# A change to a kernel

A Trainium2 kernel in Tile. Each change is traced through the code before it is run; then its result is given, and at the end why.

## The inputs

From the reference program:

~~~python
kernel_name = 'mk_cond_seq_d1_seqx_r2_8b4419'
_drawn_inputs = setup_inputs
def setup_inputs(seed: int=0):
    np.random.seed(seed)
    _w = jnp.asarray
    def _rec_inputs():
        import jax
        import jax.numpy as jnp
        _rk = jax.random.key(seed)
        x = -0.0003929 + 0.9999 * jax.random.normal(jax.random.fold_in(_rk, 1), (4, 1024, 512), jnp.float32)
        _lenS = 1024 - jax.random.randint(jax.random.fold_in(_rk, 7), (4,), 0, max(1, 1024 // 4) + 1, jnp.int32)
        _lenS2 = 1024 - jax.random.randint(jax.random.fold_in(_rk, 8), (4,), 0, max(1, 1024 // 4) + 1, jnp.int32)
        cond_256 = -0.0209273 + 1.04763 * jax.random.normal(jax.random.fold_in(_rk, 11), (4, 128), jnp.float32)
        return (x, cond_256)
    x, cond_256 = _rec_inputs()
    def _L0_cond_setup():
        import jax, jax.numpy as jnp
        import numpy as np
        EPS = 1e-06
        def act_quant(x):
            scale = 127.0 / jnp.clip(jnp.max(jnp.abs(x), axis=-1, keepdims=True), 1e-05, None)
            return jnp.clip(jnp.round(x * scale), -128.0, 127.0) / scale
        def weight_quant(w):
            scale = 1.0 / jnp.clip(jnp.mean(jnp.abs(w)), 1e-05, None)
            return jnp.clip(jnp.round(w * scale), -1.0, 1.0) / scale
        key = jax.random.key(seed)
        k0, k1, k2, k3, k4 = jax.random.split(key, 5)
        B, S, D, FF, C = (4, 2048, 512, 2048, 128)
        return {'x': jax.random.normal(k0, (B, S, D), jnp.float32), 'cond': jax.random.normal(k1, (B, C), jnp.float32), 'norm_w': jax.random.normal(k2, (D, C), jnp.float32) * 0.02, 'up_w': jax.random.normal(k3, (2 * FF, D), jnp.float32) * 0.02, 'down_w': jax.random.normal(k4, (D, FF), jnp.float32) * 0.02}
    _L0_cond_all = _L0_cond_setup()
    _L0_cond_in = {k: v for k, v in _L0_cond_all.items() if k in ('norm_w', 'up_w', 'down_w')}
    del _L0_cond_all
    return {'x': x, 'cond_256': cond_256, 'L0_cond_norm_w': _L0_cond_in['norm_w'], 'L0_cond_up_w': _L0_cond_in['up_w'], 'L0_cond_down_w': _L0_cond_in['down_w']}
def setup_inputs(seed=0):
    import zlib
    import numpy as np
    out = dict(_drawn_inputs(seed))
    spreads = {}
    factors = {}
    for name, (base, spread) in spreads.items():
        noise = np.random.default_rng([zlib.crc32(name.encode()), seed]).standard_normal(out[name].shape)
        drawn = base * np.exp(spread * noise) if base else spread * noise
        out[name] = jnp.asarray(drawn.astype(out[name].dtype))
    for name, factor in factors.items():
        out[name] = (out[name] * factor).astype(out[name].dtype)
    return out
~~~

## The kernel

This version passes the check below. Parts that the changes do not touch are left out, as marked.

~~~python
from contextlib import ExitStack
from itertools import islice, zip_longest
import concourse.bass as bass
import concourse.tile as tile
from concourse import bass_isa, mybir
from concourse.masks import make_identity
from concourse._compat import with_exitstack
F32 = mybir.dt.float32
F16 = mybir.dt.float16
BF16 = mybir.dt.bfloat16
F8 = mybir.dt.float8e4
I32 = mybir.dt.int32
# ... lines 13 to 16 left out
P = 128
# ... lines 18 to 20 left out
W_UP = 2.0**12
# ... lines 22 to 39 left out
):
    nc = tc.nc
    PE, ACT, DVE, POOL, SP = nc.tensor, nc.scalar, nc.vector, nc.gpsimd, nc.sync
    B, S, D = x.shape
    C = cond.shape[1]
    FF = down_w.shape[1]
    TOK = 512
    HALF = D // 2
    NA = TOK // P
    NK = D // P
    NJ = FF // P
    xf = x.flatten_outer_dims()
    of = out.flatten_outer_dims()
    xv = xf.rearrange("(b h a r) d -> b a r h d", b=B, h=2, a=NA)
    cpool = ctx.enter_context(tc.tile_pool(name="const", bufs=1))
    sm = ctx.enter_context(tc.tile_pool(name="small", bufs=2))
    wpool = ctx.enter_context(tc.tile_pool(name="work", bufs=2))
    psum = ctx.enter_context(tc.tile_pool(name="psum", bufs=2, space=PSUM))
    ident = cpool.tile([P, P], F32, name="ident")
    neghalf = cpool.tile([P, 4], F32, name="neghalf")
    DVE.memset(neghalf, -0.5)
    undo = cpool.tile([P, 8], F32, name="undo")
    undo_up = undo[:, :2]
    DVE.memset(undo_up, 1.0 / W_UP)
# ... lines 64 to 66 left out
    DVE.memset(w_pow[:, :, 1], 0.5 * 2.0**-100 / W_UP)
    unmagic = cpool.tile([P, 1], F32, name="unmagic")
    DVE.memset(unmagic, -MAGIC)
    one = cpool.tile([P, 2], F32, name="one")
    one, down_x = one[:, 0:1], one[:, 1:2]
    DVE.memset(one, 1.0)
    DVE.memset(down_x, 1.0 / X_UP)
    ones = one.to_broadcast([P, P])
    R = cpool.tile([P, 2, NA * 2048], F32, name="R")
# ... lines 76 to 80 left out
    SXY = cpool.tile([P, 2, 7, 2, HALF], F16, name="SXY")
    s_dram = tc.dram_tile([NJ, P, 7 * 2 * HALF], F16, name="s_dram")
    col, row = H[:, 8, 0, :32], H[:, 8, 0, 32:64]
    DVE.memset(col[:, 0:1], 0.0)
    for n in (1, 2, 4, 8, 16):
        DVE.tensor_scalar(col[:, n : 2 * n], col[:, :n], float(n), None, ALU.add)
    DVE.transpose(row, col)
    DVE.memset(ident, 0.0)
    for n in range(0, P, 32):
        c = slice(n, n + 32)
        DVE.tensor_tensor(ident[c, c], row[c], col[c], ALU.is_equal)
    warm = H[:, 9, 0].bitcast(F16)[:, :TOK]
    DVE.memset(warm, 0.0)
    am_dram = tc.dram_tile([B, 2 * TOK], F32, name="am_dram")
    rows_dram = tc.dram_tile([NK * B, P], F32, name="rows_dram")
    def t_view(b):
        v = R[:, b % 2].bitcast(F16)[:, : NA * C_ALL * 2 * HALF]
        return v.rearrange("p (a c l k t) -> p a c l k t", a=NA, c=C_ALL, l=2, k=2)
    def q_view(b):
        v = R[:, b % 2].bitcast(BF16)
        return v.rearrange("p (a h j t) -> p a h j t", a=NA, h=2, j=NJ)
    def m_view(b, h):
        return R[:, b % 2, M_AT + TOK * h : M_AT + TOK * (h + 1)]
    XP = R[:, 0, 0:4096].bitcast(F16)
    XP = XP.rearrange("p (l k t) -> p l k t", l=2, k=NK)
    S_more = R[:, 0, 4096 : 4096 + 7 * HALF].bitcast(F16).rearrange(
        "p (c w f) -> p c w f", c=7, w=2
    )
    A21 = R[:, 0, 6144 : 6144 + 768].bitcast(F16).rearrange("p (n w f) -> p n w f", n=3, w=2)
    FAST = NJ - 11
    T0 = wd.bitcast(F16).rearrange("p a b c d -> p (a b c d)")
    T0 = T0.rearrange("p (c l k t) -> p c l k t", c=4, l=2, k=2)
    KEPT = 3
    TURNED = range(NJ - KEPT, NJ)
    LATER = [NJ - 2, NJ - 1, NJ - 3, *range(NJ - KEPT)]
    def block(g):
        return g if g < NJ else LATER[g % NJ]
    def s_tile(g):
        if NJ <= g < NJ + KEPT:
            return s_tile(block(g))
        if g >= NJ:
            return SXY[:, (g + 1) % 2]
        return S_more if g % 3 == 2 else SXY[:, g % 3]
    def h_slots(g, n=1):
        s = g % NSLOT
        return H[:, s : s + n]
    def pow2_floor(t):
        ti = t.bitcast(I32)
        m = emask[: t.shape[0], : t.shape[-1]]
        DVE.tensor_tensor(ti, ti, m, ALU.bitwise_and)
    def bank(tag, bufs, shape=None, name=None):
        return psum.tile(shape or [P, TOK], F32, name=name or tag, tag=tag, bufs=bufs)
    def po_bank(name, shape=None):
        return bank("po", 3, shape, name)
    scT5 = cpool.tile([P, NK + 1, B], F32, name="scT")
    scT = scT5[:, :NK]
    DVE.memset(scT5[:, NK], 1e-30)
    dx = cpool.tile([P, B], F32, name="dx")
# ... lines 139 to 144 stand in the diff
    def cond_turn():
        pt = bank("E", 2, name="pc_t")
        PE.transpose(pt[:, :B], cn, ident[:B, :B])
        ACT.copy(cT, pt[:, :B])
    def weight_turn():
        pt = bank("E", 2, name="nw_t")
# ... lines 151 to 165 stand in the diff
            mx, v.rearrange("p k b -> p b k"), AX.X, ALU.max, apply_absolute_value=True
        )
        return mx
    def cond_over(mx, b0, b1, tag):
        pm = bank(tag, {"po": 3}.get(tag, 2), [B, P], f"pm_{b0}")[: b1 - b0]
        PE.transpose(pm, mx, ident)
        return pm
    def cond_range_steps(pm, b0, b1):
        n = b1 - b0
        dg = sm.tile([B, B], F32, name=f"dg_{b0}", tag="dg")[:n, :n]
        yield dg
        d4 = sm.tile([B, 1], F32, name=f"d4_{b0}", tag="d4")[:n]
        DVE.tensor_reduce(d4, pm, AX.X, ALU.max)
        yield
        pow2_floor(d4)
        yield
        DVE.tensor_scalar(dg, ident[:n, :n], d4, 1.0 / X_UP, ALU.mult, ALU.mult)
# ... lines 183 to 194 stand in the diff
        in_turn(steps)
        return dg
    def cond_spread(dg, b0, b1, tag):
        n = b1 - b0
        pd = bank(tag, {"po": 3}.get(tag, 2), [P, B], f"pd_{b0}")[:, :n]
        PE.matmul(pd, ones[:n, :], dg, start=True, stop=True)
# ... lines 201 to 208 stand in the diff
        PE.transpose(pr, scT.rearrange("p k b -> p (k b)"), ident)
        return pr
    def cond_rows_copy(pr):
        rows = sm.tile([NK * B, P], F32, name="rows", bufs=1)
        DVE.tensor_copy(rows, pr)
        return rows
    def cond_load_scale(b):
        sc = wpool.tile([P, D], F32, name=f"sc_{b}", tag="sc", bufs=1)
        SP.dma_start(
            out=sc.rearrange("p (k q) -> p k q", k=NK),
            in_=rows_dram.rearrange("(k b) q -> b k q", b=B)[b].partition_broadcast(P),
        )
        return sc
    def cond_bring(b, sc):
        DVE.tensor_scalar(sc, sc, ux[:, b : b + 1], None, ALU.mult)
    sw = cpool.tile([P, NJ, 2], F32, name="sw")
    sg0 = sm.tile([P, NJ, 2], F32, name="sg_0", tag="sg")
    up_v = up_w.rearrange("(t j p) d -> j p t d", t=2, p=P)
    W_SLOT = {1: 12, 2: 13, 0: 14}
    W_EARLY = {3: 11, 4: 6, 5: 7, 6: 9, 7: 10, 8: 11}
    ROW_SLOT = {2: 16, 3: 8, 4: 15, 5: 16}
    iv = {}
    pw = {}
    W_HERE = {9: 3584, 10: 4608, 11: 5632, 12: 7168}
    def wn(j):
        if j in W_HERE:
            return R[:, 1, W_HERE[j] : W_HERE[j] + 2 * D].rearrange("p (t d) -> p t d", t=2)
        return H[:, W_EARLY.get(j, W_SLOT[j % 3])]
    sf = H[:, 17].rearrange("p t (n f) -> p (t n) f", n=2)
    def w_load(j, ts=(1, 0)):
        if j > 2:
            SP.dma_start(out=wn(j), in_=up_v[j])
            return
        for t in ts:
            SP.dma_start(out=wn(j)[:, t], in_=up_v[j][:, t])
    BY_SUM = 3
    def row_place(j):
        return H[:, ROW_SLOT.get(j, 15 + j % 2)]
    def w_largest(j, t0=0, t1=2):
        t = slice(t0, t1)
        am = sm.tile([P, 2], F32, name=f"wam_{j}_{t0}", tag="wam")[:, t]
        if j >= BY_SUM:
            for n in range(2):
                jk = row_place(j).bitcast(F16)[:, n, :D]
                ACT.activation(
                    jk, wn(j)[:, n], AF.Abs, scale=0.5 / W_UP, accum_out=am[:, n : n + 1]
                )
# ... lines 256 to 261 stand in the diff
            DVE.tensor_tensor(w_pow[:, :, 0].bitcast(I32), am.bitcast(I32), emask, ALU.bitwise_and)
            yield
            DVE.tensor_reduce(sw[:, j], w_pow, AX.X, ALU.max)
        else:
            pow2_floor(am)
            yield
            DVE.scalar_tensor_tensor(sw[:, j, t], am, 2.0**-100, undo_up[:, t], ALU.max, ALU.mult)
        yield
        if j not in iv:
            iv[j] = sm.tile([P, 2], F32, name=f"iv_{j}", tag="iv", bufs=3)
        DVE.reciprocal(iv[j][:, t], sw[:, j, t])
    def in_turn(*steps):
        for _ in zip_longest(*steps):
            pass
    def w_factor(j, am, t0=0, t1=2):
        in_turn(w_factor_steps(j, am, t0, t1))
    def w_range(j, t0=0, t1=2):
        w_factor(j, w_largest(j, t0, t1), t0, t1)
    def w_gain(j):
        if j < 3:
            DVE.tensor_tensor(sg0[:, j, :], sw[:, j, :], dx[:, 0:1].to_broadcast([P, 2]), ALU.mult)
        elif j % 2 == 0 or j == NJ - 1:
            c = slice(j - 1, j + 1)
            ACT.activation(sg0[:, c], sw[:, c], AF.Copy, scale=dx[:, 0:1])
    ROWS = 2
    LATE = 6
    def w_scale(j, ts=(1, 0), eng=None):
        eng = eng or (ACT if j >= ROWS else POOL)
        for t in ts:
            w, r = wn(j)[:, t], iv[j][:, t : t + 1]
            if eng is ACT:
                ACT.activation(w, w, AF.Copy, scale=r)
            else:
                eng.tensor_scalar(w, w, r, 1.0, ALU.mult, ALU.mult)
    def w_turn(j, banks=None, ts=(1, 0)):
        if j not in pw:
            pw[j] = banks or [po_bank(f"pw_{j}_{t}") for t in (1, 0)]
        for t in ts:
            n = 1 - t
            for k in range(NK):
                PE.transpose(
                    pw[j][n][:, k * P : (k + 1) * P], wn(j)[:, t, k * P : (k + 1) * P], ident
                )
# ... lines 305 to 307 left out
    def w_split(j):
        c = slice(int(j >= FAST), 4)
        n = row_place(j).bitcast(F16).rearrange("p t (n w f) -> p (t n) w f", n=2, w=2)
        return n[:, c], wn(j).rearrange("p t (n f) -> p (t n) f", n=2)[:, c]
# ... lines 312 to 317 left out
    def w_rows_turn(j):
        n, _ = w_split(j)
        SP.dma_start_transpose(
# ... lines 321 to 339 left out
    def s_sum(j, n, eng=POOL):
        v = wn(j).rearrange("p t (n f) -> p t n f", n=2)
        a11, a12, a21, a22 = v[:, 1, 0], v[:, 1, 1], v[:, 0, 0], v[:, 0, 1]
        o, m, l, op = (
            (0, a21, a22, ALU.add), (2, a11, a21, ALU.subtract),
# ... lines 345 to 348 left out
    def s_parts(j):
        if j >= FAST:
            if j not in s_rows:
                s_rows[j] = [
                    wpool.tile([P, 2, 2, HALF], F16, name=f"s_rows_{j}_{n}", tag="xr") for n in range(2)
# ... lines 354 to 361 left out
    def s_low(j, n, eng=POOL):
        s, f = s_parts(j)[n]
        eng.tensor_tensor(s[:, :, 1], f, s[:, :, 0], ALU.subtract)
    def s_spill(j, n):
# ... lines 366 to 374 left out
        SP.dma_start(
# ... lines 376 to 378 left out
    def s_turn(j, n):
        SP.dma_start_transpose(
# ... lines 381 to 383 left out
    def s_load(g, c0, c1, turn=False):
        s, d = s_tile(g)[:, c0:c1], s_dram[block(g), :, c0 * 2 * HALF : c1 * 2 * HALF]
        if turn and block(g) not in TURNED:
            SP.dma_start_transpose(s.rearrange("p c w (k f) -> p (c w k) f", k=2), d)
        else:
            SP.dma_start(out=s.rearrange("p c w f -> p (c w f)"), in_=d)
# ... lines 390 to 398 left out
    wsum = cpool.tile([P, 2 * NK], F32, name="wsum")
    HF = FF // 2
    ND = 2 * NK
    D_HERE = 6
    dn = {}
    tn = {}
    def d_part(n):
        if n in (6, 7) and n not in dn:
            return R[:, 1, (n - 6) * HF : (n - 5) * HF]
# ... lines 408 to 410 left out
    def d_load(n):
        c, u, _ = d_at(n)
        SP.dma_start(out=d_part(n), in_=down_w[c * P : (c + 1) * P, u * HF : (u + 1) * HF])
    def d_sum(n):
        jk = wpool.tile([P, HF], BF16, name=f"djk_{n}", tag="gm" if n >= D_HERE else "sc", bufs=1)
        ACT.activation(jk, d_part(n), AF.Abs, accum_out=wsum[:, n : n + 1])
    def d_total():
        DVE.tensor_reduce(wmean, wsum, AX.X, ALU.add)
        POOL.partition_all_reduce(wmean, wmean, P, bass_isa.ReduceOp.add)
    def d_mean():
        DVE.tensor_scalar(wmean, wmean, 1.0 / (D * FF), 1e-5, ALU.mult, ALU.max)
        DVE.reciprocal(wsc, wmean)
    D_WD = {3: 2, 4: 1, 5: 3}
    def d_fetch(n):
# ... lines 425 to 427 left out
        else:
            tag = {0: "xn", 1: "xt", 2: "nx", 6: "xn", 7: "nx"}[n]
            dn[n] = wpool.tile([P, HF], F32, name=f"dn_{n}", tag=tag, bufs=1)
# ... lines 431 to 449 left out
    def rsqrt(ssq, rs, eng=POOL):
        eng.tensor_scalar(ssq, ssq, 1.0 / D, EPS, ALU.mult, ALU.add)
        POOL.tensor_tensor(rs, ssq, neghalf[:, : rs.shape[-1]], ALU.pow)
    class Tokens:
        def __init__(self, b, a, at=None, nx_at=None):
            self.b, self.a = b, a
            if at is None:
                if b == 1 and a % 2:
                    v = wpool.tile([P, 2 * TOK], F32, name=f"xa_{b}_{a}", tag="am", bufs=1)
                    self.xn = v.rearrange("p (h d) -> p h d", h=2)
                else:
                    self.xn = wpool.tile([P, 2, D], F32, name=f"xn_{b}_{a}", tag="xn", bufs=1)
                self.xt = wpool.tile([P, 4, HALF], F32, name=f"xt_{b}_{a}", tag="xt", bufs=1)
# ... lines 463 to 468 left out
        def load(self):
            SP.dma_start(out=self.xn, in_=xv[self.b, self.a])
        def square(self, h):
            b, a = self.b, self.a
            if self.ssq is None:
                self.ssq = sm.tile([P, 2], F32, name=f"ssq_{b}_{a}", tag="ssq")
            jk = self.xt.rearrange("p (h n) d -> p h (n d)", h=2)
            ACT.activation(
                jk[:, h], self.xn[:, h], AF.Square, accum_out=self.ssq[:, h : h + 1]
            )
        def root(self):
            self.rs = sm.tile([P, 2], F32, name=f"rs_{self.b}_{self.a}", tag="rs")
            rsqrt(self.ssq, self.rs)
        def norm(self):
            self.square(0)
            self.square(1)
            self.root()
        def scale(self, sc, h):
            xn, r = self.xn[:, h], self.rs[:, h : h + 1]
            if self.b == 1:
                DVE.scalar_tensor_tensor(xn, xn, r, sc, ALU.mult, ALU.mult)
            else:
                ACT.activation(xn, xn, AF.Copy, scale=r)
                POOL.tensor_tensor(xn, xn, sc, ALU.mult)
        def sum(self, n, eng=POOL):
# ... lines 494 to 496 left out
            o, m, l, op = (
                (3, b22, b12, ALU.subtract), (1, b12, b11, ALU.subtract),
                (2, xt[:, 3], b11, ALU.add), (0, b21, xt[:, 2], ALU.subtract),
            )[n]
            eng.tensor_tensor(xt[:, o], m, l, op)
        def scale_and_sum(self, sc):
            for h in range(2):
                self.scale(sc, h)
# ... lines 505 to 513 left out
        def place(self):
            if self.nx_at is None and self.b == 1 and self.a:
                self.nx = toks[0].nx
            elif self.nx_at is None:
                self.nx = wpool.tile(
                    [P, C_ALL, 2, HALF], F16, name=f"nx_{self.b}_{self.a}", tag="nx", bufs=1
                )
            else:
                v = h_slots(self.nx_at, 2).bitcast(F16).rearrange("p s h t -> p (s h t)")
# ... lines 523 to 533 left out
        def turn(self, part=None):
            c = slice(0, C_ALL) if part is None else (slice(0, 2), slice(2, 3), slice(3, 7))[part]
            SP.dma_start_transpose(
# ... lines 537 to 550 left out
    def product(c, g, ps, start, stop):
        s = s_tile(g)[:, PLACE[c]]
        s = s.rearrange("p w (k f) -> p w k f", k=2)
        o = ps.rearrange("p (a t) -> p a t", t=P)
        for n, (w, l, k) in enumerate(TERMS):
            PE.matmul(
# ... lines 557 to 560 left out
    def plain(j, t, h, ps):
# ... lines 562 to 564 left out
        terms = [(w, 1 - w, k) for k in range(NK) for w in (1, 0)]
        high = [(0, 0, k) for k in range(NK)]
        terms = high + terms if j < 2 else terms + high
        for n, (w, l, k) in enumerate(terms):
            PE.matmul(
                ps, a[k // 2][:, w, k % 2, :], XP[:, l, k, h * TOK : (h + 1) * TOK],
# ... lines 571 to 573 left out
    def t0_whole(m, k0, h, eng=DVE):
        v = XP[:, :, k0 : k0 + 2, h * TOK : (h + 1) * TOK]
        eng.tensor_tensor(TMP[m], v[:, 0], v[:, 1], ALU.add)
# ... lines 577 to 583 left out
    def gains(b):
        sg[b] = sm.tile([P, NJ, 2], F32, name=f"sg_{b}", tag="sg")
        DVE.tensor_scalar(sg[b], sw, dx[:, b : b + 1], None, ALU.mult)
    def gain(g, t):
        return sg[g // NJ][:, block(g), t : t + 1]
    def h_half(g, h):
        if g >= NJ and g % NJ in (2, 3):
            g ^= 1
        return h_slots(g)[:, 0, h]
    def nothing():
        pass
    WHOLE = 4
    halves = {}
    def half_gate(j, h):
        tag = ("po", 3) if j == WHOLE else ("A", 2) if h or j == 1 else ("B", 1)
        halves[j, h] = [bank(*tag, name=f"pg_{j}_{h}")]
        plain(j, 1, h, halves[j, h][0])
    def half_gelu(j, h):
        t1 = wpool.tile([P, TOK], F32, name=f"g_{j}_{h}", tag="t1")
        ACT.activation(t1, halves[j, h][0], AF.Gelu, scale=gain(j, 1))
        halves[j, h].append(t1)
    def half_value(j, h):
        tag = ("po", 3) if j == WHOLE and not h else ("E", 2)
        halves[j, h].append(bank(*tag, name=f"pv_{j}_{h}"))
        plain(j, 0, h, halves[j, h][-1])
    def half_out(j, h):
        _, t1, pv = halves.pop((j, h))
        DVE.scalar_tensor_tensor(h_half(j, h), pv, gain(j, 0), t1, ALU.mult, ALU.mult)
# ... lines 612 to 619 stand in the diff
            if n in between:
                between[n]()
            a = [gate[:, 0], gate[:, 1]] if t else [a21, a22]
            a = a[k // 2].rearrange("p w (k f) -> p w k f", k=2)
            PE.matmul(
                ps[t], a[:, w, k % 2, :], XP[:, l, k, :TOK],
                start=w + l + k == 0, stop=l == 1 and k == NK - 1,
            )
        t1 = wpool.tile([P, TOK], F32, name="g_0_0", tag="t1")
        ACT.activation(t1, ps[1], AF.Gelu, scale=gain(0, 1))
        DVE.scalar_tensor_tensor(h_half(0, 0), ps[0], gain(0, 0), t1, ALU.mult, ALU.mult)
    live = {}
    class Slot:
        def __init__(self, g):
            self.g = g
        def first(self):
            self.A = bank("A", 2, name=f"A_{self.g}")
            product(0, self.g, self.A, True, True)
        def first_copy(self):
            self.B = bank("B", 1, name=f"B_{self.g}")
            ACT.copy(self.B, self.A)
        def fourth(self):
            self.E = bank("E", 2, name=f"E_{self.g}")
            product(4, self.g, self.E, True, True)
        def fourth_copy(self):
            self.v = wpool.tile([P, TOK], F32, name=f"v_{self.g}", tag="v")
            ACT.copy(self.v, self.E)
        def fifth(self):
            product(5, self.g, self.A, False, True)
        def fifth_copy(self):
            self.t2 = wpool.tile([P, TOK], F32, name=f"t2_{self.g}", tag="t2")
            ACT.copy(self.t2, self.A)
        def second(self):
            product(1, self.g, self.B, False, True)
        def second_gelu(self):
            self.t1 = wpool.tile([P, TOK], F32, name=f"t1_{self.g}", tag="t1")
            ACT.activation(self.t1, self.B, AF.Gelu, scale=gain(self.g, 1))
        def third(self):
            product(3, self.g, self.A, False, True)
        def third_out(self):
            DVE.scalar_tensor_tensor(
                h_half(self.g, 0), self.A, gain(self.g, 0), self.t1, ALU.mult, ALU.mult
            )
        def gate(self):
            product(2, self.g, self.E, False, True)
        def gate_sum(self):
            DVE.tensor_tensor(self.t2, self.E, self.t2, ALU.add)
        def gate_gelu(self):
            ACT.activation(self.t2, self.t2, AF.Gelu, scale=gain(self.g, 1))
        def value(self):
            product(6, self.g, self.A, False, True)
        def value_sum(self):
            DVE.tensor_tensor(self.v, self.A, self.v, ALU.add)
        def value_out(self):
            DVE.scalar_tensor_tensor(
                h_half(self.g, 1), self.v, gain(self.g, 0), self.t2, ALU.mult, ALU.mult
# ... lines 676 to 678 left out
    ):
# ... lines 680 to 699 left out
        prev.gate_sum()
# ... lines 701 to 709 left out
    def pair_max(b, i, h):
# ... lines 711 to 715 left out
        def largest():
            gm.append(wpool.tile([P, TOK], F32, name=f"gm_{b}_{i}_{h}", tag="gm", bufs=1))
            DVE.tensor_reduce(gm[0], v, AX.X, ALU.max, apply_absolute_value=True)
        return [largest, lambda: DVE.tensor_tensor(m, m, gm[0], ALU.max)]
    ready = sm.tile([P, 1], F32, name="ready", bufs=1)
    DVE.memset(ready, 0.0)
    def get_ready():
        POOL.partition_all_reduce(ready, ready, P, bass_isa.ReduceOp.max)
    def am_tile(b):
        return wpool.tile([P, 2 * TOK], F32, name=f"am_{b}", tag="am", bufs=1)
    def token_max(b, h, am):
        c = slice(h * TOK, (h + 1) * TOK)
        POOL.partition_all_reduce(am[:, c], m_view(b, h), P, bass_isa.ReduceOp.max)
    def token_scale(h, am):
        c = slice(h * TOK, (h + 1) * TOK)
        yield 0.5, lambda: DVE.tensor_scalar(
            am[:, c], am[:, c], 1e-5, 1.0 / 127.0, ALU.max, ALU.mult
        )
        def part(n):
            c = slice(n * P, (n + 1) * P)
            return lambda: DVE.reciprocal(am[:, c], am[:, c])
        for n in range(h * NA, (h + 1) * NA):
            yield 0.9, part(n)
    FOLD = 16
    def token_row(h, am):
        few = sm.tile([P, TOK // FOLD], F32, name=f"few_{h}", tag="few")[:FOLD]
        v = am[0:1, h * TOK : (h + 1) * TOK]
        SP.dma_start(out=few, in_=v.rearrange("o (p n) -> o p n", p=FOLD))
        return few
    def token_fold(h, few):
        row = wpool.tile([P, TOK], F32, name=f"row_{h}", tag="gm", bufs=1)[0:1]
        DVE.tensor_scalar(few, few, 1e-5, 1.0 / 127.0, ALU.max, ALU.mult)
        DVE.reciprocal(few, few)
        SP.dma_start(out=row.rearrange("o (p n) -> o p n", p=FOLD), in_=few)
        return row
    def token_spread(b, h, row, am):
        c = slice(h * TOK, (h + 1) * TOK)
        POOL.partition_broadcast(am[:, c], row, P)
        SP.dma_start(out=am_dram[b : b + 1, c], in_=row)
    def token_turn(b, am, h0=0, h1=2):
        c = slice(h0 * TOK, h1 * TOK)
        SP.dma_start(out=am_dram[b : b + 1, c], in_=am[0:1, c])
    def token_undo(b, dq, h0=0, h1=2):
        n = slice(h0 * NA, h1 * NA)
        v = am_dram[b : b + 1, h0 * TOK : h1 * TOK].rearrange("o (n p) -> p (o n)", p=P)
        SP.dma_start(out=dq[:, n], in_=v)
        def bring():
            DVE.reciprocal(dq[:, n], dq[:, n])
            DVE.tensor_scalar(dq[:, n], dq[:, n], wmean, None, ALU.mult)
# ... lines 765 to 771 left out
    def quant_scale(b, i, h, s):
        v, _ = grid_of(b, i, h)
        r = s[:, h * TOK : (h + 1) * TOK].rearrange("p (o t) -> p o t", o=1)
        DVE.tensor_tensor(v, v, r.to_broadcast([P, 2, TOK]), ALU.mult)
    def quant_round(b, i, h):
        v, q = grid_of(b, i, h)
        DVE.tensor_scalar(q, by_tile(v), MAGIC, MAGIC, ALU.add, ALU.subtract)
    def quant_up(b, i, h):
        v, _ = grid_of(b, i, h)
        ACT.activation(v, v, AF.Copy, bias=MAGIC)
    def quant_down(b, i, h):
        v, q = grid_of(b, i, h)
        ACT.activation(q, by_tile(v), AF.Copy, bias=-MAGIC)
# ... lines 785 to 787 left out
    def down_load(b, h, a):
        xr = wpool.tile([P, D], F32, name=f"xr_{b}_{h}_{a}", tag="xr")
        SP.dma_start(out=xr, in_=xf[rows_of(b, h, a), :])
        return xr
    def down_mm(b, h, a, po, js, y0=0, y1=2):
        q = q_view(b)
        n = NJ // 2
        for m in js:
            j = block(b * NJ + m)
            PE.matmul(
# ... lines 798 to 802 left out
    def down_end(b, h, a, po, xr, dq, c=slice(None), eng=SP):
        n = h * NA + a
        DVE.scalar_tensor_tensor(xr, po, dq[:, n : n + 1], xr, ALU.mult, ALU.add)
        eng.dma_start(out=of[rows_of(b, h, a), c], in_=xr)
    class Pair:
# ... lines 808 to 810 left out
        def part(self, h, u, dt=BF16):
            v = R[:, self.b % 2].bitcast(dt)
            v = v.rearrange("p (a h u n) -> p a h u n", a=NA, h=2, u=2)
            return v[:, self.a, h, u]
        def sum1(self, place):
            self.s[1] = place.bitcast(BF16)
            DVE.tensor_tensor(self.s[1], self.part(1, 0), self.part(1, 1), ALU.add)
        def sums(self, place2=None, place4=None):
            a11, a12, a21 = self.part(0, 0), self.part(0, 1), self.part(1, 0)
            self.s[2] = place2.bitcast(F16) if place2 is not None else self.part(0, 0, F16)
            self.s[4] = place4.bitcast(F16) if place4 is not None else self.part(0, 1, F16)
# ... lines 822 to 825 left out
        def product(self, w, name, bank, half, start, stop):
# ... lines 827 to 829 left out
            for j in range(n):
                m, po = t[:, :, j], bank[:, half * HALF : (half + 1) * HALF]
                po = po.rearrange("p (c o) -> p c o", c=2)
                PE.matmul(
# ... lines 834 to 836 left out
        def first(self, banks):
# ... lines 838 to 840 left out
            m1 = k3[:, HALF:].rearrange("p (y o) -> p y o", y=1).to_broadcast([P, 2, HALF])
# ... lines 842 to 851 left out
        def third_onto(self):
            for h in range(2):
                self.onto(h, self.banks[2][:, :HALF], slice(HALF, D))
# ... lines 855 to 862 left out
        def fifth(self):
# ... lines 864 to 866 left out
            for h in range(2):
                SP.dma_start(out=of[rows_of(self.b, h, self.a), :], in_=self.xrs[h])
        def onto(self, h, v, c):
            n = h * NA + self.a
            xr = self.xrs[h][:, c]
            DVE.scalar_tensor_tensor(xr, v, self.dq[:, n : n + 1], xr, ALU.mult, ALU.add)
    ctx.enter_context(tc.manual_schedule())
    start_t = sm.tile([P, 1], F32, name="start_t", bufs=1)
    eps = sm.tile([P, 1], F32, name="eps", bufs=1)
    DVE.memset(eps, EPS)
    ACT.dma_start(out=cn, in_=cond)
    X0 = H[:, 4:8].rearrange("p s h d -> p (s h) d")
    def first_load(n, m=1):
        SP.dma_start(
# ... lines 881 to 883 left out
    ssq0 = sm.tile([P, 8], F32, name="ssq0", bufs=1)
    rs0 = sm.tile([P, 8], F32, name="rs0", bufs=1)
    def first_sum(n, eng=ACT):
        v, j, a = X0[:, n], junk[:, n % 4], ssq0[:, n : n + 1]
        if eng is ACT:
            ACT.activation(j, v, AF.Square, accum_out=a)
        else:
            eng.scalar_tensor_tensor(j, v, 1.0, v, ALU.mult, ALU.mult, accum_out=a)
    def rsqrt_root(n, m):
        z = sm.tile([P, m], F32, name=f"newton_{n}", bufs=1)
        ACT.activation(z, ssq0[:, n : n + m], AF.Sqrt, scale=1.0 / D, bias=eps)
        return z
    def rsqrt_steps(n, m, z):
        t, y = ssq0[:, n : n + m], rs0[:, n : n + m]
        ms = sm.tile([P, m], F32, name=f"mean_sq_{n}", bufs=1)
        DVE.reciprocal(y, z)
        yield
        DVE.tensor_scalar(ms, t, 1.0 / D, EPS, ALU.mult, ALU.add)
        yield
        DVE.tensor_tensor(z, y, y, ALU.mult)
        yield
        DVE.scalar_tensor_tensor(z, z, -0.5, ms, ALU.mult, ALU.mult)
        yield
        DVE.scalar_tensor_tensor(y, z, 1.5, y, ALU.add, ALU.mult)
    def first_scale(n, eng):
        r = rs0[:, n : n + 1]
        if eng is ACT:
            ACT.activation(X0[:, n], X0[:, n], AF.Copy, scale=r)
        else:
            eng.tensor_scalar(X0[:, n], X0[:, n], r, 1.0, ALU.mult, ALU.mult)
    def first_turn(n, pts):
        for k in range(NK):
            c = (n % NA) * P
            PE.transpose(pts[k][:, c : c + P], X0[:, n, k * P : (k + 1) * P], ident)
    def first_high(h, k, pt):
        c = slice(h * TOK, (h + 1) * TOK)
        ACT.activation(XP[:, 0, k, c], pt, AF.Copy, scale=scT[:, k, 0:1])
    def first_low(h, k, pt, eng=DVE):
        c = slice(h * TOK, (h + 1) * TOK)
        eng.scalar_tensor_tensor(
            XP[:, 1, k, c], pt, scT[:, k, 0:1], XP[:, 0, k, c], ALU.mult, ALU.subtract
        )
    def keep_warm(n, pz=None):
# ... lines 927 to 990 stand in the diff
    first_high(0, 2, ptx[2])
    first_high(0, 3, ptx[3])
    factor = w_factor_steps(1, am)
    in_turn(islice(factor, 1))
    w_gain(0)
    in_turn(factor)
    w_scale(1)
    first_low(0, 0, ptx[0])
    def second_part():
        w_turn(0, ts=(0,))
# ... lines 1001 to 1006 stand in the diff
        first_sum(5)
# ... lines 1008 to 1013 stand in the diff
        ((2, "x"), d_round, 0), ((2, "x"), d_sign, 0), ((2, "y"), d_round, 1),
        ((3, "x"), d_sign, 1), ((3, "x"), d_round, 2), ((3, "y"), d_sign, 2), ((3, "y"), d_round, 3),
        ((4, "x"), d_sign, 3), ((4, "x"), d_round, 4), ((5, "x"), d_sign, 4), ((5, "x"), d_round, 5),
        ((6, "x"), d_sign, 5), ((6, "x"), d_round, 6), ((6, "y"), d_sign, 6), ((6, "y"), d_round, 7),
        ((7, "x"), d_sign, 7),
    ]
    D_MOVES = {
        0: ((lambda j: s_spill(j, 0), 15),), 1: ((lambda j: s_spill(j, 0), 13),),
        3: ((d_turn, 0), (d_fetch, 6), (d_fetch, 7)), 4: ((d_turn, 1),), 6: ((d_turn, 2),), 7: ((d_turn, 3),),
    }
    def second_slot():
        w_turn(1)
        w_high(1)
        first_scale(4, ACT)
        first_scale(5, DVE)
        w_low(1)
    toks, ams, made = {}, {}, {}
    def next_turn(n):
        if ("x", 0) not in made:
            for k in range(NK):
                made["x", k] = po_bank(f"ptx_1_{k}") if k < 3 else bank("A", 2, name="ptx_1_3")
        first_turn(n, [made["x", k] for k in range(NK)])
    def token_load(a):
        toks[a] = Tokens(1, a)
        toks[a].load()
# ... lines 1039 to 1042 left out
    def range_of(j):
        ams[j] = w_largest(j)
# ... lines 1045 to 1050 left out
    T0_SUMS = [
        lambda: t0_sum(3, 3, 1, ALU.subtract), lambda: t0_sum(1, 1, 0, ALU.subtract),
        lambda: t0_sum(0, 3, 0, ALU.add), lambda: t0_sum(2, 2, 0, ALU.subtract),
# ... lines 1054 to 1057 left out
    BOTH = (POOL, DVE)
    STEPS = {
        "turn": next_turn,
        "x_scale": lambda n: first_scale(n, ACT if n % 2 == 0 else DVE),
        "x_high": lambda k: first_high(1, k, made["x", k]),
        "x_low": lambda k: first_low(1, k, made["x", k]),
        "w_load": w_load, "w_range": range_of, "w_factor": lambda j: w_factor(j, ams[j]),
        "w_gain": w_gain, "w_scale": lambda j, t: w_scale(j, (t,)),
# ... lines 1066 to 1070 left out
        "c_largest": keep("mx", lambda: cond_largest(1, B)),
        "c_over": keep("pm", lambda: cond_over(made["mx"], 1, B, "po")),
        "c_range": keep("dg", lambda: cond_range(made["pm"], 1, B)),
        "c_spread": keep("pd", lambda: cond_spread(made["dg"], 1, B, "po")),
        "c_undo": lambda: cond_undo(made["pd"], 1, B),
        "c_rows": keep("pr", cond_rows),
        "c_copy": keep("rows", lambda: cond_rows_copy(made["pr"])),
        "c_store": lambda: SP.dma_start(out=rows_dram, in_=made["rows"]),
# ... lines 1079 to 1081 left out
        "t_root": lambda a: toks[a].root(), "t_scale": lambda a, h: toks[a].scale(made["sc"], h),
        "t_sum": lambda a, n, e=0: toks[a].sum(n, BOTH[e]), "t_high": lambda a, n: toks[a].high(n),
        "t_low": lambda a, n: toks[a].low(DVE, n), "t_turn": lambda a, n: toks[a].turn(n),
        "max": lm, "o_whole": lambda m, k, h: t0_whole(m, k, h, POOL),
# ... lines 1086 to 1091 left out
    SLOT_STEPS = (
        "first", "first_copy", "fourth", "fourth_copy", "fifth", "fifth_copy", "second",
        "second_gelu", "third", "third_out", "gate", "gate_sum", "gate_gelu", "value", "value_sum",
        "value_out",
    )
    def take(steps):
        for step in steps.split():
            name, *at = step.split(".")
            STEPS[name](*map(int, at))
    FIRST_BATCH = """
# ... lines 1102 to 1104 left out
        w_load.3 w_scale.2.0 x_low.1 o_whole.0.0.0 x_low.3 gate.0.1 w_load.10 d_load.6 w_range.3 out.1.0
        w_load.9 w_scale.2.1 s_sum.1.2.1 rows_high.2 s_sum.1.3.1 s_high.1.1 w_factor.3 w_scale.3.0 s_high.1.0
        gate.1.1 c_rows gelu.0.1 rows_low.2 w_load.4 w_range.4 s_spill.0.0 o_WHOLE.3.2.1 w_load.5 w_scale.3.1
        rows_high.3 s_low.1.0.1 rows_turn.2 s_sum.2.0.1 s_sum.2.2 s_low.1.1.1 t_square.0.0 w_factor.4 s_sum.2.1
        s_spill.1.0 w_scale.4.0 o_WHOLE.1.0.1 value.0.1 w_load.13 value.1.1 c_copy c_store rows_low.3 out.0.1
        gelu.1.1 w_scale.4.1 gate.2.0 w_gain.2 value.2.0 rows_turn.3 t_square.0.1 rows_high.4 s_spill.2.1 c_load
        o_sum.0 s_sum.2.3 c_largest o_sum.1 rows_low.4 w_range.5 s_spill.3.1 gate.2.1 s_high.2.1 s_high.2.0
        s_low.2.0.1 o_high.1 gelu.2.0 s_spill.2.0 s_sum.3.0.1 w_factor.5 s_sum.3.1.1 out.1.1 out.2.0 s_sum.3.2
        w_load.14 s_low.2.1 s_high.3.0 s_sum.3.3 o_low.1 w_scale.5.0 w_load.6 s_low.3.0.1 s_sum.4.0.1
        w_scale.5.1 s_high.3.1 rows_turn.4 gate.3.0 rows_high.5 rows_low.5 value.2.1 c_over gate.3.1 value.3.0
        c_range c_spread gelu.2.1 o_high.3 o_low.3 s_low.3.1.1 s_spill.3.0 gate.4.0 gate.4.1 w_gain.4 gelu.3.0
        d_sum.6 s_sum.4.2 s_sum.4.3.1 s_sum.4.1 s_high.4.1 s_high.4.0 w_range.6 max.0.0.0 rows_turn.5 s_low.4.1
        o_sum.2 w_load.7 o_sum.3 s_low.4.0.1 w_factor.6 w_scale.6.1 s_sum.5.0.1 s_sum.5.2.1 s_sum.5.3
        s_spill.4.2 s_spill.5.1 s_high.5.0 s_low.5.0 out.2.1 max.0.1.0 slot.5.0 s_spill.4.1 s_turn.5.0 gelu.3.1
        value.3.1 slot.5.2 w_scale.6.0 rows_high.6 out.3.0 s_sum.6.0.1 o_high.2 s_sum.5.1 s_high.5.1 d_sum.7
# ... lines 1120 to 1122 left out
        w_factor.7 s_low.6.0 w_factor.8 max.1.0.1 s_turn.6.0 s_low.6.1 slot.5.4 slot.5.5 s_spill.6.0 w_scale.7.0
        s_spill.6.1 out.4.0 s_sum.7.0.1 value.4.1 w_scale.7.1 s_sum.7.1 slot.5.13 w_gain.6 rows_high.7
        s_sum.7.2.1 slot.6.0 s_high.7.0 s_low.7.0 rows_low.7 s_spill.4.0 w_scale.8.1 w_scale.8.0 rows_high.8
# ... lines 1126 to 1130 left out
        w_scale.9.1 w_scale.9.0 rows_high.9 t_low.0.2 rows_turn.8 slot.6.8 s_high.8.1 slot.6.9 s_low.8.0
        s_spill.7.1 s_spill.8.0 t_low.0.1 t_turn.0.2 t_high.0.0 slot.7.3 slot.7.4 s_turn.8.0 w_range.10
        s_sum.9.0 slot.8.0 slot.7.6 slot.5.15 w_factor.10 slot.7.10 t_low.0.0 slot.7.5 t_square.1.1 slot.6.10
        s_low.8.1 rows_low.9 slot.7.7 slot.7.13 s_sum.9.2.1 s_spill.8.2 w_scale.10.1 t_square.1.0 slot.8.1
        slot.8.6 s_sum.9.1 s_high.9.0 s_turn.8.1 w_scale.10.0 slot.6.11 slot.7.11 slot.7.12 rows_high.10
        s_sum.9.3 rows_turn.9 s_high.9.1 slot.7.14 slot.7.8 slot.8.7 slot.7.9 slot.8.2 slot.6.12 s_low.9.0
        s_sum.10.0.1 slot.6.15 w_range.11 s_turn.9.0 slot.7.15 w_factor.11 rows_low.10 slot.9.0 w_scale.11.0
        t_root.1 s_sum.10.2.1 slot.9.1 slot.8.3 s_spill.9.0 s_low.9.1 s_sum.10.3.1 s_high.10.0 slot.8.4 slot.9.2
        slot.9.3 s_turn.9.1 slot.9.4 slot.9.5 w_gain.10 slot.9.10 s_sum.10.1.1 t_scale.1.0 s_low.10.0
        w_scale.11.1 t_turn.0.0 rows_turn.10 max.3.0.0 w_range.12 s_spill.9.2 t_scale.1.1 t_sum.1.0 slot.9.13
        slot.9.14 t_sum.1.2 s_high.10.1 t_turn.0.1 rows_high.11 s_low.10.1.1 s_sum.11.1 w_factor.12 t_load.2
        slot.9.6 w_gain.12 t_high.1.1 slot.9.7 slot.8.5 w_scale.12.0 slot.8.10 slot.9.11 slot.9.8 s_spill.10.0
        slot.9.12 rows_low.11 slot.9.9 max.3.0.1 slot.8.13 s_sum.11.0 s_sum.11.2 s_high.11.0 s_low.11.0.1
        t_low.1.1 s_sum.11.3 s_high.11.1 slot.8.14 slot.10.0 slot.10.1 s_turn.10.0 w_scale.12.1 t_high.1.0
# ... lines 1145 to 1150 left out
        s_turn.11.1 slot.11.5 slot.11.2 slot.10.11 w_scale.13.1 rows_turn.12 slot.12.0 w_range.14 w_scale.13.0
        slot.11.3 t_scale.2.0 s_spill.11.1 slot.11.7 s_sum.13.0 s_turn.12.0 s_sum.13.2 rows_high.13 slot.11.13
        slot.11.10 t_scale.2.1 t_sum.2.1 t_sum.2.0.1 w_factor.14 w_load.15 w_gain.14 s_spill.10.1 s_sum.13.3
        s_spill.12.2 w_scale.14.0 slot.11.14 slot.12.1 slot.10.12 rows_low.13 slot.11.11 slot.11.12 slot.10.15
        slot.12.2 slot.12.4 s_turn.12.1 t_turn.1.1 t_turn.1.0 s_sum.13.1.1 slot.12.6 t_sum.2.2 rows_turn.13
        s_high.13.0 slot.12.5 slot.11.8 t_sum.2.3.1 w_scale.14.1 slot.11.15 slot.12.7 slot.12.13 rows_high.14
        s_spill.12.0 slot.11.9 slot.12.3 s_low.13.0 s_turn.13.0 s_sum.14.0.1 slot.13.0 w_range.15 w_factor.15
        gains s_high.13.1 w_scale.15.0 s_low.13.1 slot.12.14 slot.12.10 max.4.0.0 s_sum.14.1.1 slot.13.1
        s_sum.14.2 s_high.14.0 s_sum.14.3 slot.13.2 slot.13.3 max.4.0.1 s_low.14.0.1 t_turn.1.2 t_high.2.2
        slot.13.4 slot.13.5 rows_low.14 slot.12.8 s_turn.13.1 w_scale.15.1 s_high.14.1 t_load.3 t_low.2.2
# ... lines 1161 to 1188 left out
    class Filler:
        def __init__(self):
            self.items = []
        def add(self, slot, cost, f, due=None):
# ... lines 1193 to 1208 left out
    def after(now, n=1):
# ... lines 1210 to 1213 left out
    def add_pair(dve, act, b, i, h, at, then=None):
        steps = pair_max(b, i, h)
# ... lines 1216 to 1250 left out
    for b in range(1, B):
# ... lines 1252 to 1254 left out
        am = am_tile(b - 1)
# ... lines 1256 to 1274 left out
        steps = {}
# ... lines 1276 to 1378 left out
    am = am_tile(b)
# ... lines 1380 to 1405 left out
    for at in ((0, 0), (1, 0), (0, 1), (1, 1), (0, 2)):
# ... lines 1407 to 1412 left out
    def first_half():
        half_max(0)
        few = token_row(0, am)
# ... lines 1416 to 1424 left out
    def half_steps(h):
        for i in range(NJ // 2):
            yield lambda i=i: quant_scale(b, i, h, am)
            if i in ((1, 4, 7) if h else (2, 7)):
                yield lambda i=i: quant_round(b, i, h)
# ... lines 1430 to 1443 left out
    for at in ((1, 2), (0, 3)):
# ... lines 1445 to 1454 left out
    few = token_row(1, am)
# ... lines 1456 to 1520 left out
~~~

## The check

Each version is built for the chip and then run in the instruction-level simulator with its race detector on. The run must end, and the outputs must be finite and agree with the reference within bounds. A version can fail by a data race, a semaphore race, a deadlock, NaN or inf, wrong values, a read of memory that it has not written, or a refusal by the build. The simulator fills memory that was never written with NaN and refuses most reads of bytes that still belong to an earlier tile. Tile gives a tile its slot at its first write; tiles of one tag take their slots in the order in which the code first writes them, while other ready work may be reordered; a deadlock over slots is found when the kernel is built. The race detector takes semaphore waits and drains, with what follows from them, as order. Queue order serves between TensorE's matmuls and transposes, except in the row-tile case below; on another engine it does not order a compute instruction's write after an earlier compute instruction's read, whatever the distance. It also counts as data races, when nothing orders them, two engines on one PSUM bank and 32-partition quadrant, reads included; two matmuls from different row tiles of one tiling mode into one bank and quadrant; and two Pool instructions in which different Q7 cores both read or both write the same 16 partitions, the cores being counted from each operand's start partition. A wait on an engine's compute instruction covers its earlier compute instructions. Most reads of SBUF or PSUM bytes last written under another tensor's name are refused, padding included.

## Change 1, to the kernel above

~~~diff
--- before.py
+++ after.py
@@ -139,6 +139,7 @@
     ux = cpool.tile([P, B], F32, name="ux")
     nw = R[:, 1, 0:512].rearrange("p (k c) -> p k c", k=NK)
     nwT = R[:, 1, 512:1024]
+    dots = R[:, 1, 1024 : 1024 + C]
     cT = R[:, 1, 1024 + C : 1024 + C + B]
     junk = R[:, 1, 2048:4096].rearrange("p (n d) -> p n d", d=D)
     cn = H[0:B, 3, 0, :C]
@@ -151,15 +152,26 @@
         for k in range(NK):
             PE.transpose(pt[:, k * P : (k + 1) * P], nw[:, k], ident)
         ACT.copy(nwT, pt)
-    def cond_scale(ps):
-        for k in range(NK):
+    def cond_scale_rest(ps, ks):
+        n = B - 1
+        for k in ks:
             PE.matmul(
-                ps[:, k * B : (k + 1) * B], nwT[:, k * P : (k + 1) * P], cT,
+                ps[:, k * n : (k + 1) * n], nwT[:, k * P : (k + 1) * P], cT[:, 1:B],
                 start=True, stop=True,
             )
-    def cond_add(ps):
-        DVE.tensor_scalar(scT, ps.rearrange("p (k b) -> p k b", b=B), 1.0, None, ALU.add)
+    def cond_first_row():
+        pc = bank("B", 1, name="pc")
+        PE.matmul(pc[:, :C], ones[:1, :], cn[:1], start=True, stop=True)
+        return pc
+    def cond_scale(b, rows):
+        for k in range(NK):
+            DVE.scalar_tensor_tensor(
+                dots, nw[:, k], 1.0, rows[:, :C], ALU.mult, ALU.mult, accum_out=scT[:, k, b : b + 1]
+            )
     def cond_largest(b0, b1):
+        if b0 == 0:
+            v = scT[:, :, b0:b1]
+            DVE.tensor_scalar(v, v, 1.0, None, ALU.add)
         v = scT5[:, :, b0:b1]
         mx = sm.tile([P, B], F32, name=f"mx_{b0}", tag="mx")[:, : b1 - b0]
         DVE.tensor_reduce(
@@ -183,12 +195,18 @@
     def cond_range_one(pm):
         d1 = sm.tile([B, 1], F32, name="d4_0", tag="d4")[:1]
         DVE.tensor_reduce(d1, pm, AX.X, ALU.max)
+        yield d1
         pow2_floor(d1)
-        return d1
     def cond_spread_one(d1):
         pd = bank("A", 2, [P, B], "pd_0")[:, :1]
         PE.matmul(pd, down_x[:1].to_broadcast([1, P]), d1, start=True, stop=True)
         return pd
+    def cond_undo_steps(pd):
+        DVE.reciprocal(ux[:, 0:1], pd)
+        yield
+        DVE.tensor_scalar(scT[:, :, 0], scT[:, :, 0], ux[:, 0:1], None, ALU.mult)
+        yield
+        DVE.tensor_copy(dx[:, 0:1], pd)
     def cond_range(pm, b0, b1):
         steps = cond_range_steps(pm, b0, b1)
         dg = next(steps)
@@ -201,8 +219,6 @@
         return pd
     def cond_undo(pd, b0, b1):
         DVE.reciprocal(ux[:, b0:b1], pd)
-        if b0 == 0:
-            DVE.tensor_scalar(scT[:, :, 0], scT[:, :, 0], ux[:, 0:1], None, ALU.mult)
         DVE.tensor_copy(dx[:, b0:b1], pd)
     def cond_rows():
         pr = po_bank("pr", [NK * B, P])
@@ -256,6 +272,18 @@
             return am
         DVE.tensor_reduce(am, wn(j)[:, t], AX.X, ALU.max, apply_absolute_value=True)
         return am
+    def gate_sum():
+        am = sm.tile([P, 2], F32, name="wam_0_1", tag="wam")[:, 1:2]
+        jk = junk[:, 0].bitcast(F16)[:, :D]
+        ACT.activation(jk, wn(0)[:, 1], AF.Abs, scale=0.5 / W_UP, accum_out=am)
+        return am
+    def gate_factor_steps(am):
+        pow2_floor(am)
+        yield
+        DVE.tensor_scalar(sw[:, 0, 1:2], am, 0.5 * 2.0**-100 / W_UP, None, ALU.max)
+        yield
+        iv[0] = sm.tile([P, 2], F32, name="iv_0", tag="iv", bufs=3)
+        DVE.reciprocal(iv[0][:, 1:2], sw[:, 0, 1:2])
     def w_factor_steps(j, am, t0=0, t1=2):
         t = slice(t0, t1)
         if j >= BY_SUM:
@@ -612,8 +640,7 @@
     def plain_first(between):
         ps = {1: bank("E", 2, name="pg_0_0"), 0: bank("A", 2, name="pv_0_0")}
         gate, a21, a22 = a_parts(0)
-        order = [(1, w, 0, k) for w in range(2) for k in range(2)]
-        order += [(1, w, 0, k) for k in range(2, NK) for w in range(2)]
+        order = [(1, w, 0, k) for k in range(NK) for w in range(2)]
         order += [(0, w, 0, k) for w in range(2) for k in range(NK)]
         order += [(t, 0, 1, k) for k in range(NK) for t in (1, 0)]
         for n, (t, w, l, k) in enumerate(order):
@@ -927,64 +954,67 @@
         pz = pz or bank("A", 2, name="pz")
         for i in range(n):
             PE.matmul(pz, warm[:, :P], warm, start=True, stop=True)
-    def cond_undo_steps(pd):
-        DVE.reciprocal(ux[:, 0:1], pd)
-        yield
-        DVE.tensor_scalar(scT[:, :, 0], scT[:, :, 0], ux[:, 0:1], None, ALU.mult)
-        yield
-        DVE.tensor_copy(dx[:, 0:1], pd)
     first_load(0, 2)
     SP.dma_start(out=nw, in_=norm_w.rearrange("(k p) c -> p k c", p=P))
-    ACT.activation(start_t, one, AF.Gelu)
+    ACT.activation(start_t, one, AF.Sqrt)
+    SP.dma_start(out=R[:, 0, 0:320], in_=x.flatten_outer_dims()[0:128, 0:320])
     first_load(2, 2)
     w_load(0)
     w_load(1)
     first_load(4, 2)
     first_load(6, 2)
     w_load(2)
-    keep_warm(5)
+    keep_warm(3)
+    pc = cond_first_row()
+    keep_warm(2)
+    cond_turn()
+    keep_warm(1)
     first_sum(0)
     first_sum(1, DVE)
-    rsqrt(ssq0[:, 0:2], rs0[:, 0:2], DVE)
-    cond_turn()
-    keep_warm(1)
+    root = rsqrt_root(0, 2)
+    in_turn(rsqrt_steps(0, 2, root))
     weight_turn()
+    cond_scale(0, pc)
+    mx = cond_largest(0, 1)
+    first_scale(0, ACT)
     pz = bank("A", 2, name="pz")
     keep_warm(2, pz)
-    ps = bank("E", 2, name="ps")[:, : NK * B]
-    cond_scale(ps)
-    first_sum(2)
-    first_sum(3, DVE)
-    rsqrt(ssq0[:, 2:4], rs0[:, 2:4], DVE)
-    first_scale(0, ACT)
-    first_scale(1, ACT)
-    am = w_largest(0, 1, 2)
-    factor = w_factor_steps(0, am, 1, 2)
-    in_turn(islice(factor, 1))
-    cond_add(ps)
-    in_turn(islice(factor, 1))
-    mx = cond_largest(0, 1)
-    in_turn(factor)
-    w_scale(0, (1,), POOL)
+    ps = bank("E", 2, name="ps")[:, : NK * (B - 1)]
+    cond_scale_rest(ps, (0,))
     keep_warm(1, pz)
     ptx = [po_bank(f"ptx_0_{k}") for k in range(3)] + [bank("A", 2, name="ptx_0_3")]
     first_turn(0, ptx)
     pm = cond_over(mx, 0, 1, "E")
+    first_sum(2)
+    first_sum(3, DVE)
+    root = rsqrt_root(2, 2)
+    am = gate_sum()
+    factor = gate_factor_steps(am)
+    newton = rsqrt_steps(2, 2, root)
+    steps = cond_range_one(pm)
+    dg = next(steps)
+    in_turn(steps)
+    keep_warm(2, pz)
+    pd = cond_spread_one(dg)
+    keep_warm(2, pz)
+    first_scale(1, ACT)
+    in_turn(islice(newton, 2))
+    in_turn(cond_undo_steps(pd), newton)
+    in_turn(factor)
+    w_scale(0, (1,), POOL)
+    first_scale(3, DVE)
+    first_scale(2, ACT)
     first_turn(1, ptx)
+    first_turn(3, ptx)
+    first_turn(2, ptx)
+    w_turn(0, [bank("E", 2, name="pw_0_1"), bank("B", 1, name="pw_0_0")], (1,))
+    cond_scale_rest(ps, (1, 2, 3))
     am = w_largest(0, 0, 1)
-    dg = cond_range_one(pm)
-    first_scale(2, ACT)
-    first_scale(3, ACT)
-    w_turn(0, [bank("E", 2, name="pw_0_1"), bank("B", 1, name="pw_0_0")], (1,))
-    pd = cond_spread_one(dg)
+    factor = w_factor_steps(0, am, 0, 1)
+    first_high(0, 0, ptx[0])
     w_high(0, (1,))
-    first_turn(2, ptx)
-    first_turn(3, ptx)
-    factor = w_factor_steps(0, am, 0, 1)
-    in_turn(islice(factor, 1))
-    in_turn(cond_undo_steps(pd), factor)
+    in_turn(factor)
     w_low(0, (1,))
-    first_high(0, 0, ptx[0])
     w_scale(0, (0,))
     first_high(0, 1, ptx[1])
     am = w_largest(1)
@@ -1001,6 +1031,9 @@
         w_high(0, (0,))
         w_low(0, (0,))
         w_gain(1)
+        ACT.activation(
+            scT[:, :, 1:], ps.rearrange("p (k b) -> p k b", b=B - 1), AF.Copy, bias=1.0
+        )
         for k in range(1, NK):
             first_low(0, k, ptx[k])
         first_sum(4)
@@ -1008,6 +1041,7 @@
         first_sum(6)
         first_sum(7)
         rsqrt(ssq0[:, 4:8], rs0[:, 4:8], DVE)
+        ACT.activation(start_t, neghalf[:, 0:1], AF.Gelu)
     D_LATE = [
         ((0, "y"), d_sum, 0), ((0, "y"), d_sum, 1), ((1, "x"), d_sum, 4), ((1, "x"), d_sum, 3),
         ((1, "y"), d_sum, 2), ((1, "y"), d_sum, 5),
~~~

### Trace

1. Hunks in order.
 - `dots` is a new name on R[:, 1, 1024:1152].
 - `cond_scale_rest` writes `ps` (tag E) for batches 1 to 3. `cond_first_row` writes `pc` (tag B). `cond_scale` writes `dots` and accumulates into scT. `cond_largest` adds 1 for batch 0.
 - `cond_range_one` becomes a generator, and `cond_undo_steps` moves up. `cond_undo` loses its b0 == 0 branch.
 - `gate_sum` and `gate_factor_steps` are new: tag wam, junk, sw[:, 0, 1], iv_0.
 - `plain_first` reorders its first eight matmuls.
 - The prologue is rewritten: Sqrt preload, an extra DMA into R[:, 0, 0:320], Newton roots, and the order on banks A, B, E and po.
 - `second_part` gains the ACT write of scT[:, :, 1:] from `ps`, and a Gelu preload follows it.

2. `dots`: does it overlap a neighbour? C = 128, so it covers 1024..1151. nwT ends at 1024 and cT starts at 1024 + C = 1152. junk starts at 2048. No overlap, and `dots` is never read.

3. Batch-0 scale. `PE.matmul(pc[:, :C], ones[:1, :], cn[:1]...)` has K=1, M=128, N=128, so every partition gets cond row 0. `cn` is loaded by `ACT.dma_start(out=cn, in_=cond)` beforehand. For each k, the `scalar_tensor_tensor` multiplies nw[:, k] (norm_w rows k*128+p) by that row and sums 128 columns into scT[:, k, 0]. Only one tensor input is in PSUM, so the two-PSUM-input limit in the Trainium skill's PSUM page is kept. `first_sum` on DVE uses the same accumulator form. The added 1.0 is in `cond_largest` for b0 == 0 only, before the maximum; scT5[:, NK] was memset. The values agree with the removed `cond_add`.

4. Batches 1 to 3. ps is [128, 12], and k writes columns 3k..3k+2 from cT[:, 1:4]. Does each `start=True` destroy earlier columns? The Trainium skill's PSUM page says first_mm clears bits over the bank and leaves the data, and each k is a complete group, so nothing later accumulates on the cleared columns. `ps.rearrange("p (k b) -> p k b", b=B - 1)` matches scT[:, :, 1:], and `bias=1.0` adds the one. This is written in `second_part`, ahead of `c_largest` and `c_rows` in the batch. nwT stays untouched until then: the early W_HERE loads start at column 3584, and `d_load.6`, which does reuse columns from 0, comes later and is tracked within R.

5. The stray DMA `SP.dma_start(out=R[:, 0, 0:320], ...)`. Does it damage XP? 320 fp32 are 640 fp16, that is XP[l=0, k=0, t 0..639]. `first_high(0, 0, ...)` overwrites 0..511 and `x_high` with k=0 overwrites 512..1023, each before its half is read. The write is under R's name, and XP is a view of R, so the later ACT writes depend on it. It looks like a delay on the queue and alters no result.

6. Gate range of block 0. `gate_sum` gives the sum of 0.5/W_UP·|w|, its power of two is taken, and the floor is 0.5·2^-100/W_UP, as w_pow holds for BY_SUM blocks. With |w| averaging about 0.016 the sum is about 8.2, giving sw = 4/4096 in a typical row and scaled weights near 80 there, well inside fp16. sw feeds both the reciprocal and `w_gain(0)`, so the scale is undone exactly. The value half, by maximum, is scaled about 64 times larger. In the later Winograd sums that costs the gate some six bits out of the roughly 22 of a high/low fp16 pair, leaving around 1e-5. That is small beside the int8 rounding; the exact bound is not printed.
 iv_0 is created here. `w_factor_steps(0, am, 0, 1)` then finds `j in iv` and fills only column 0. Both columns are written before their `w_scale`.

7. Newton order. `in_turn(islice(newton, 2))` runs the reciprocal and the mean. `in_turn(cond_undo_steps(pd), newton)` runs the other three instructions, so rs0[:, 2:4] is ready before `first_scale(3, DVE)` and `first_scale(2, ACT)`. `next(steps)` yields d1 after the reduce, and `in_turn(steps)` runs `pow2_floor`. The name `gate_sum` at function level does not collide with the Slot method, which is reached through `prev.`.

8. `plain_first` order: eight gate terms still come first, with (1, 0, 0, 0) first, so `start` holds on the first write. The total stays 24, so the `between` keys still fall within the range. The eight gate terms still precede the value terms that need the second half.

9. Tags E and B. E order: pc_t, nw_t, ps, pm_0, pw_0_1, pg_0_0. ps now lives until `second_part`. pw_0_1 can take the slot of pm_0, whose only reader is the reduce before it. pg_0_0 can take pw_0_1's slot after `w_low(0, (1,))`. So allocation from free slots needs two at most. B: pc is finished after `cond_scale(0, pc)`, before pw_0_0 is first written.

10. Tag A, two slots. pz is written, then ptx_0_3 in `first_turn(0, ptx)`, which is read until `first_low(0, 3)`. Then come
 `keep_warm(2, pz)`, `pd = cond_spread_one(dg)`, `keep_warm(2, pz)`.
 Does pd_0 wait for pz, whose last matmuls are written after it? Yes in written order: both slots are held at pd_0's first write, and pz ends only after the second `keep_warm(2, pz)`. A strictly textual PE order would be a cycle.
 The last two pz matmuls, however, read only `warm`, write only pz, and depend on nothing from pd. pz already owns its slot, so they are ready work, and ready work may be reordered ahead of an instruction that lacks a slot. They then run, pz is released, and pd_0 takes its bank. First-write order within tag A (pz, ptx_0_3, pd_0) is kept. What remains uncertain is `ctx.enter_context(tc.manual_schedule())`, whose effect on that freedom is not shown.

11. ACT tables: Sqrt is needed by `rsqrt_root`, Gelu later. Here the two preloads, activations into `start_t`, which nothing reads, affect time only. `eps` is memset before its first use as bias, and `neghalf` is memset as well.

12. Weighing. No race, unwritten read or wrong formula follows from the printed lines. The riskiest point is pd_0's slot while pz is still in use, which becomes a build deadlock if PE order is rigid. It closes because the second `keep_warm(2, pz)` is independent and ready. The forecast is a pass, with deadlock as the main alternative.

Verdict before the run: it passes the check (chance of passing: 60 in 100).

### Result

The version deadlocked.

~~~text
DeadlockException: Deadlock detected!
Tile pd_0_198 (needed by I-199, InstMatmult from kernel.py::202) is waiting for a slot of tag 'A' of pool 'psum' (bufs=2); all of that tag's slots are held by ptx_0_3_180, pz_171.
If the tiles on a line above must be live at the same time, raise bufs= for their tag or give some of them another tag.
  line 1550, in kernel: with _tile.TileContext(nc) as tc:
~~~

## Trying a fix

Step 10 found this: pd_0_198, first written at I-199, lacks an 'A' slot while pz_171 awaits the later keep_warm(2, pz) and ptx_0_3_180 awaits first_low. The schedule stays rigid. Tag B suits pd_0: pc is already spent, pw_0_0 comes later, and the warming order stays.

~~~diff
--- before.py
+++ after.py
@@ -199,5 +199,5 @@
         pow2_floor(d1)
     def cond_spread_one(d1):
-        pd = bank("A", 2, [P, B], "pd_0")[:, :1]
+        pd = bank("B", 1, [P, B], "pd_0")[:, :1]
         PE.matmul(pd, down_x[:1].to_broadcast([1, P]), d1, start=True, stop=True)
         return pd
~~~

Tag B then holds pc, pd_0 and pw_0_0 in turn: cond_scale has read pc before, and cond_undo_steps ends pd_0 before second_part first writes pw_0_0. Tag A keeps pz and ptx_0_3 only, and pz ends before pv_0_0. No bank is added. The risk left is a second fault that the build stop hid, such as the gate's smaller scale or an order in left-out lines; the printed slot orders close. Chance of passing: 85 in 100.

The patched version passed the check.

The pass confirms that the slot cycle is gone, and that no second fault lay behind it for the check; the patched version was not run on a chip. The patch cures the fault and keeps every `keep_warm` in its place. It gives up one freedom: `pw_0_0` now waits until `pd_0` has been read. Moving the last `keep_warm(2, pz)` ahead of `cond_spread_one(dg)` would also free `pz` in time, untested.

## Why change 1 failed

The rule comes from the check: a tile takes its slot at its first write, and a deadlock over slots is found at the build. A slot must therefore be freed by work that can come before that write. Under `tc.manual_schedule()` the later matmuls did not move ahead. Before the change the last `keep_warm(1, pz)` came ahead of `first_turn(0, ptx)`, so `pz` was already free.

On a chip. The build stops while the instructions are being ordered, so no program exists and nothing reaches a chip.

The trace in hindsight. Step 10 found the exact place and then closed it wrongly: it assumed that the later matmuls, being ready, would be moved ahead of the waiting one. `ctx.enter_context(tc.manual_schedule())` is printed, and it argues against letting the builder rescue a written order; the step named it and still closed in favour of a pass.

A comparison with the old lines would also have shown it: there no `keep_warm` into `pz` stood after the first write of `ptx_0_3`, and the change adds two, one on each side of `pd_0`.

Step 12 made the same choice by ranking deadlock as the alternative. The counts in step 9 for tags E and B hold, and the pass of the patched version bears them out, with `pd_0` fitting into B between `pc` and `pw_0_0`. Step 6's loss of about six bits in the gate is an estimate; the patched version keeps that scale and its outputs agree within the bounds.

To carry over. When a change adds a use of an old PSUM tile after the first write of a newer tile of the same tag, count the live tiles at that first write in written order. Under `tc.manual_schedule()`, do not rely on later work on the same engine being moved ahead to free a slot.
